# A change to a kernel

A Trainium2 kernel in Tile for eight cores. Each change is traced through the code before it is run; then its result is given, and at the end why.

## The inputs

From the reference program:

~~~python
kernel_name = 'mk_vit_tower_d1_tok_img768_r4_1c338b'
~~~

The reference program's inputs, by name, type and shape, before any split over the cores:

~~~text
x: bfloat16 [32, 3, 96, 96]
L0_tok_ln1_w: bfloat16 [768]
L0_tok_ln1_b: bfloat16 [768]
L0_tok_W: bfloat16 [768, 192]
L0_tok_b: bfloat16 [192]
L0_tok_ln2_w: bfloat16 [192]
L0_tok_ln2_b: bfloat16 [192]
L0_tok_cls: bfloat16 [1, 192]
L0_tok_pos: bfloat16 [37, 192]
L0_attn_A_re: bfloat16 [192, 64]
L0_attn_A_im: bfloat16 [192, 64]
L0_attn_B_mat: bfloat16 [192, 64]
L0_attn_C_mat: bfloat16 [192, 64]
L0_attn_delta: bfloat16 [192]
L0_ffn_gate_weight: bfloat16 [16, 192]
L0_ffn_Wg: bfloat16 [16, 768, 192]
L0_ffn_Wu: bfloat16 [16, 768, 192]
L0_ffn_Wd: bfloat16 [16, 192, 768]
L0_ffn_Ws_g: bfloat16 [384, 192]
L0_ffn_Ws_u: bfloat16 [384, 192]
L0_ffn_Ws_d: bfloat16 [192, 384]
~~~

## The kernel

This version passes the check below.

~~~python
import contextlib
import ml_dtypes
import numpy as np
from concourse import bass, mybir
BF = mybir.dt.bfloat16
FP = mybir.dt.float32
ALU = mybir.AluOpType
AF = mybir.ActivationFunctionType
ALL = [list(range(8))]
P = 128
D = 192
H = 96
ROWS = 74
TOK = 148
NT = 8 * TOK
CAP = 148
NF = 37
EPS = 1e-5
def input_shard_spec():
    ax = ("core_a", "core_b", "hbm")
    return {
        "x": (ax, None, None, None),
        "L0_attn_A_re": (ax, None),
        "L0_attn_A_im": (ax, None),
        "L0_attn_B_mat": (ax, None),
        "L0_attn_C_mat": (ax, None),
        "L0_attn_delta": (ax,),
        "L0_ffn_Wg": (ax, None, None),
        "L0_ffn_Wu": (ax, None, None),
        "L0_ffn_Wd": (ax, None, None),
    }
class Packed:
    def __init__(self):
        self.parts, self.at, self.n = [], {}, 0
    def add(self, name, a):
        a = np.asarray(a, np.float32)
        rows = a.shape[0]
        flat = a.reshape(rows, -1)
        full = np.zeros((P, flat.shape[1]), np.float32)
        full[:rows] = flat
        if full.shape[1] % 2:
            full = np.concatenate([full, np.zeros((P, 1), np.float32)], 1)
        self.at[name] = (rows, self.n, flat.shape[1])
        self.parts.append(full)
        self.n += full.shape[1]
    def array(self, dtype):
        return np.ascontiguousarray(np.concatenate(self.parts, 1).astype(dtype))
def build_constants():
    early, dft, late, fp, pick = Packed(), Packed(), Packed(), Packed(), Packed()
    early.add("ident", np.eye(P))
    half = np.zeros((P, 4))
    half[:64, 0] = half[64:, 1] = 1
    half[:64, 2] = half[64:, 3] = -1
    early.add("half", half)
    f = np.arange(NF)
    L = 2 * NF - 1
    fwd = np.zeros((ROWS, 2, 111))
    inv = np.zeros((111, 2, ROWS))
    fk3 = np.zeros((126, 3, 111))
    w = np.where(f == 0, 1.0, 2.0) / L
    for t in range(NF):
        ang = 2 * np.pi * ((f * t) % L) / L
        cos, sin = np.cos(ang), np.sin(ang)
        for e in range(2):
            r = e * NF + t
            fwd[r, e] = np.concatenate([cos - sin, -sin, cos])
            inv[:, e, r] = np.concatenate([w * (cos - sin), -w * cos, -w * sin])
        for i in range(3):
            fk3[i * 42 + t, i] = np.concatenate([cos, cos - sin, -sin - cos])
    dft.add("fwd", fwd)
    dft.add("inv", inv)
    dft.add("fk3", fk3)
    rep = np.arange(P) % 64
    ex = np.arange(P) // 64
    step = [2.0 / 64 ** (k + 1) for k in range(3)]
    late.add("blk", (ex[:, None] == ex[None, :]).astype(np.float32))
    late.add("tri", np.triu(np.ones((P, P)), 1))
    late.add("iota", np.tile(np.arange(1, CAP + 1), (P, 1)))
    late.add("emask", np.stack([np.stack([(ex == 0) * s, (ex == 1) * s], 1) for s in step], 1))
    e2 = np.zeros((98, 2))
    e2[96, 0] = e2[97, 1] = 1
    late.add("e2", e2)
    slot = np.full((P, 3), -7.0)
    slot[:, 0] = slot[:, 1] = np.arange(1, P + 1)
    for p in range(64):
        if p % 32 < CAP - P:
            slot[p, 2] = P + 1 + p % 32
    fp.add("slot", slot)
    sel = np.zeros((P, 144))
    sel[np.arange(P), 64 + np.arange(P) % 16] = 1
    late.add("sel", sel)
    hs = np.zeros((ROWS, 2, 2, 80))
    for tok in range(TOK):
        hs[tok % ROWS, tok // ROWS, tok % 2, 16 * (tok % 10 // 2) + tok // 10] = 1
    late.add("hs", hs)
    pick.add("erow", np.stack([ex == 0, ex == 0, ex == 1, ex == 1]))
    mult = np.concatenate([np.arange(6), 6 * np.arange(7)])
    fp.add("odd", -(np.arange(32) % 2.0)[:, None])
    fp.add("mult", np.tile(mult, (P, 1)))
    reset = np.ones((4, 10))
    reset[:, 0] = 0
    fp.add("reset", np.tile(reset.reshape(1, -1), (P, 1)))
    fp.add("thr0", (-1 + rep * step[0])[:, None])
    for k in range(2):
        fp.add("c%d" % k, (rep * step[k + 1] - step[k] - rep * step[k])[:, None])
    return early, dft, late, fp, pick, step
EARLY, DFT, LATE, FPC, PICK, STEP = build_constants()
def kernel(tc, ins, outs):
    nc = tc.nc
    ET = mybir.EngineType
    ins = {k: v[tuple(slice(None) for _ in v.shape)] for k, v in ins.items()}
    out = outs[0][:, :, :]
    V, S, G, T, SP = nc.vector, nc.scalar, nc.gpsimd, nc.tensor, nc.sync
    early_d = nc.inline_tensor(EARLY.array(ml_dtypes.bfloat16), name="c_early")
    dft_d = nc.inline_tensor(DFT.array(ml_dtypes.bfloat16), name="c_dft")
    late_d = nc.inline_tensor(LATE.array(ml_dtypes.bfloat16), name="c_late")
    fp_d = nc.inline_tensor(FPC.array(np.float32), name="c_fp")
    pick_d = nc.inline_tensor(PICK.array(ml_dtypes.bfloat16)[0:4], name="c_pick")
    XW = D + 2
    x2_pad = nc.dram_tensor("x2_all", [8, 160, D], BF)[:, :, :]
    x2_all = x2_pad[:, 0:TOK, :].rearrange("r (j p) f -> r j p f", j=2)
    sc_pad = nc.dram_tensor("sc_all", [8, 160, 32], BF)[:, :, :]
    sc_all = sc_pad[:, 0:TOK, :].rearrange("r (j p) f -> r j p f", j=2)
    q_d = nc.dram_tensor("q_d", [20, P], BF)[:, :]
    gpid = G.partition_id()
    with tc.sbuf_pool(name="sb", bufs=1) as sb, contextlib.ExitStack() as stack, \
            tc.manual_schedule(engines={ET.PE, ET.Activation, ET.DVE, ET.SP, ET.Pool}):
        def st(name, shape, dt=FP):
            return sb.tile(shape, dt, name=name)
        def const(tile, packed, name):
            rows, at, n = packed.at[name]
            return tile[0:rows, at:at + n]
        S.preload_act_table_set("silu_and_others")
        X = [st("X%d" % j, [36, 16, 6, 16], BF) for j in range(2)]
        def load_x(j):
            SP.dma_start(out=X[j][:].rearrange("p a b c -> p (a b c)"), in_=ins["x"][2 * j:2 * j + 2].rearrange("b c (nh ph) w -> (b c nh) (ph w)", ph=16))
        def load_abcd(eng, k):
            eng.dma_start(out=abcd[:, k, :], in_=ins[names[k]].rearrange("(i a) n -> i (a n)", a=2))
        load_x(0)
        ce = st("ce", [P, EARLY.n], BF)
        SP.dma_start(out=ce[:], in_=early_d[:, :])
        load_x(1)
        abcd = st("abcd", [12, 4, P], BF)
        names = ["L0_attn_A_re", "L0_attn_A_im", "L0_attn_B_mat", "L0_attn_C_mat"]
        dl = st("dl", [12, 2], BF)
        W = st("W", [P, 2, 3, D], BF)
        wb = st("wb", [P, 2, 2, 3], BF)
        cf = st("cf", [P, FPC.n], FP)
        b0 = st("b0", [1, D], BF)
        SP.dma_start(out=dl[:], in_=ins["L0_attn_delta"].rearrange("(i a) -> i a", a=2))
        load_abcd(SP, 0)
        SP.dma_start(out=W[:].rearrange("p h c d -> p h (c d)"), in_=ins["L0_tok_W"].rearrange("(h p c) d -> p h (c d)", h=2, c=3))
        G.dma_start(out=cf[:], in_=fp_d[:, :])
        for k in (1, 2, 3):
            load_abcd(G, k)
        for k, nm in ((0, "w"), (1, "b")):
            G.dma_start(out=wb[:, k], in_=ins["L0_tok_ln1_" + nm].rearrange("(h p c) -> p h c", h=2, c=3))
        G.dma_start(out=b0[:], in_=ins["L0_tok_b"].unsqueeze(0))
        w2 = st("w2", [ROWS, D], BF)
        b2 = st("b2", [ROWS, D], BF)
        pos = st("pos", [ROWS, D], BF)
        SP.dma_start(out=w2[:], in_=ins["L0_tok_ln2_w"].unsqueeze(0).broadcast_to([ROWS, D]))
        SP.dma_start(out=pos[:], in_=ins["L0_tok_pos"].unsqueeze(0).broadcast_to([2, NF, D]))
        for e in range(2):
            SP.dma_start(out=b2[e * NF + 1:(e + 1) * NF, :], in_=ins["L0_tok_ln2_b"].unsqueeze(0).broadcast_to([NF - 1, D]))
        SP.dma_start(out=b2[0:NF + 1:NF, :], in_=ins["L0_tok_cls"].broadcast_to([2, D]))
        Wsg = st("Wsg", [P, 3, D], BF)
        Wsu = st("Wsu", [P, 3, D], BF)
        Wsd = st("Wsd", [96, 2, 384], BF)
        Wg = st("Wg", [P, 2, 6, D], BF)
        Wu = st("Wu", [P, 2, 6, D], BF)
        Wd = st("Wd", [96, 2, 2, 768], BF)
        cd = st("cd", [P, DFT.n], BF)
        SP.dma_start(out=cd[:], in_=dft_d[:, :])
        gw = st("gw", [16, D], BF)
        SP.dma_start(out=gw[:], in_=ins["L0_ffn_gate_weight"])
        SP.dma_start(out=Wg[:].rearrange("p e i d -> p e (i d)"), in_=ins["L0_ffn_Wg"].rearrange("e (p i) d -> p e (i d)", i=6))
        SP.dma_start(out=Wu[:].rearrange("p e i d -> p e (i d)"), in_=ins["L0_ffn_Wu"].rearrange("e (p i) d -> p e (i d)", i=6))
        SP.dma_start(out=Wsu[:], in_=ins["L0_ffn_Ws_u"].rearrange("(p i) d -> p i d", i=3))
        SP.dma_start(out=Wsg[:], in_=ins["L0_ffn_Ws_g"].rearrange("(p i) d -> p i d", i=3))
        cl = st("cl", [P, LATE.n], BF)
        cp = st("cp", [4, PICK.n], BF)
        SP.dma_start(out=cl[:], in_=late_d[:, :])
        SP.dma_start(out=cp[:], in_=pick_d[:, :])
        ident = const(ce, EARLY, "ident")
        half = const(ce, EARLY, "half")
        fwd = const(cd, DFT, "fwd").rearrange("p (e f) -> p e f", e=2)
        inv = const(cd, DFT, "inv").rearrange("p (e r) -> p e r", e=2)
        fk3 = const(cd, DFT, "fk3").rearrange("p (i f) -> p i f", i=3)
        low = st("low", [96, D + 32], BF)
        G.memset(low[:], -3.0)
        wsrc = st("wsrc", [P, 512], BF)
        V.memset(wsrc[:], 1.0)
        onesb = wsrc[:, 0:P]
        XT = [[st("XT%d%d" % (j, c), [P, ROWS, 2], BF) for c in range(3)] for j in range(2)]
        for j in range(2):
            for c in range(3):
                V.memset(XT[j][c][:, 0:ROWS:NF, :], 0.0)
        rows = st("rows", [33, TOK], BF)
        V.memset(rows[:], 0.0)
        epsc = st("epsc", [P, 2])
        V.memset(epsc[:, 0:1], EPS)
        V.memset(epsc[:, 1:2], EPS * EPS)
        wbl = st("wbl", [P, 6, 33], BF)
        V.memset(wbl[:], 0.0)
        e32 = st("e32", [1, 33], BF)
        V.memset(e32[:], 0.0)
        V.memset(e32[:, 32:33], 1.0)
        qb = st("qb", [P, P], BF)
        G.memset(qb[:], 0.0)
        zrow = st("zrow", [1, 2 * D], BF)
        V.memset(zrow[:], 0.0)
        x2 = st("x2", [ROWS, 2, D], BF)
        scr = st("scr", [ROWS, 2, 32], BF)
        xsc = st("xsc", [P, 10, 32], BF)
        xall = st("xall", [P, 10, XW], BF)
        ohT = st("ohT", [P, 3, 1280], BF)
        orow = st("orow", [P, 3, D], BF)
        def warm(n, cols=512):
            for _ in range(n):
                T.matmul(pfil[:, 0:cols], lhsT=onesb, rhs=wsrc[:, 0:cols], start=True, stop=True)
        WgT = st("WgT", [96, 2, 2, 6, P], BF)
        WuT = st("WuT", [96, 2, 2, 6, P], BF)
        WdT = st("WdT", [P, 2, 6, D], BF)
        WsgT = st("WsgT", [96, 2, 3, P], BF)
        WsuT = st("WsuT", [96, 2, 3, P], BF)
        WsdT = st("WsdT", [P, 3, D], BF)
        ash = st("ash", [P, 3, 2, 5, 16], BF)
        sgs, ups = st("sgs", [P, 3, 160], BF), st("ups", [P, 3, 160], BF)
        h1 = st("h1", [ROWS, 2, D])
        h1s = st("h1s", [ROWS, 2, 2, D], BF)
        sent = st("sent", [32, TOK], BF)
        recv = st("recv", [4, 8, TOK], BF)
        pfp = stack.enter_context(tc.psum_pool(name="pfill", bufs=1))
        pfil = pfp.tile([P, 512], FP, name="pfil")
        hs = const(cl, LATE, "hs").rearrange("p (j o n) -> p j o n", j=2, o=2)
        def residual(o):
            for j in range(2):
                for k in range(2):
                    T.matmul(pfil[0:80, o * D:(o + 1) * D], lhsT=hs[:, j, o, :], rhs=h1s[:, j, k, :], start=False, stop=False)
        pa = stack.enter_context(tc.psum_pool(name="pa", bufs=3))
        def psa(name, dt=FP):
            return pa.tile([P, 512 if dt == FP else 1024], dt, name=name, tag="psa")
        with tc.psum_pool(name="p1", bufs=4) as pp:
            def ps(name, dt=FP):
                return pp.tile([P, 512 if dt == FP else 1024], dt, name=name, tag="ps")
            def flip_weight(which, e, h, copy=None, ps=psa):
                pt = ps("pt%s%d%d" % (which, e, h), BF)
                if which in "gu":
                    src, dst = (Wg, WgT) if which == "g" else (Wu, WuT)
                    for i in range(6):
                        T.transpose(out=pt[0:96, i * P:(i + 1) * P], in_=src[:, e, i, h * 96:(h + 1) * 96], identity=ident)
                    pair = dst[:, h, e], pt[0:96, 0:768].rearrange("p (i f) -> p i f", i=6)
                else:
                    for ii in range(3):
                        for hh in range(2):
                            T.transpose(out=pt[:, ii * D + hh * 96:ii * D + hh * 96 + 96], in_=Wd[:, e, hh, 3 * h + ii::6], identity=ident[0:96, 0:96])
                    pair = WdT[:, e, 3 * h:3 * h + 3, :], pt[:, 0:576].rearrange("p (i d) -> p i d", i=3)
                return copy(*pair) if copy else pair
            def flip_shared(src, dst, nm, copy=None, ps=psa):
                pt = ps("pt" + nm, BF)
                if nm == "sd":
                    for i in range(3):
                        for h in range(2):
                            T.transpose(out=pt[:, i * D + h * 96:i * D + h * 96 + 96], in_=Wsd[:, h, i::3], identity=ident[0:96, 0:96])
                    pair = WsdT[:], pt[:, 0:576].rearrange("p (i d) -> p i d", i=3)
                else:
                    for h in range(2):
                        for i in range(3):
                            T.transpose(out=pt[0:96, (h * 3 + i) * P:(h * 3 + i + 1) * P], in_=src[:, i, h * 96:(h + 1) * 96], identity=ident)
                    pair = dst[:], pt[0:96, 0:768].rearrange("p (h i f) -> p h i f", h=2, i=3)
                return copy(*pair) if copy else pair
            warm(5)
            tp = ps("tpABC", BF)
            pd = ps("pdel")
            prm = st("prm", [P, 5, 12])
            dlb = st("dlb", [12, 2, 64], BF)
            pxt0, XR = [], []
            for j in range(2):
                XR.append(st("XR%d" % j, [36, 6, 16, 16], BF))
            V.tensor_copy(XR[0][:], X[0][:].rearrange("p ph nw pw -> p nw ph pw"))
            V.tensor_copy(dlb[:], dl[:].unsqueeze(2).broadcast_to([12, 2, 64]))
            V.tensor_copy(XR[1][:], X[1][:].rearrange("p ph nw pw -> p nw ph pw"))
            def patches(j):
                pxt0.append(ps("pxt0%d" % j, BF))
                XRf = XR[j][:].rearrange("p nw ph pw -> p (nw ph pw)")
                for s in range(12):
                    T.transpose(out=pxt0[j][:, s * 36:(s + 1) * 36], in_=XRf[:, s * P:(s + 1) * P], identity=ident[0:36, 0:36])
            patches(0)
            T.matmul(pd[:, 0:12], lhsT=dlb[:].rearrange("p a n -> p (a n)"), rhs=ident[0:12, 0:12], start=True, stop=True)
            for k in (1, 0):
                T.transpose(out=tp[:, k * 12:(k + 1) * 12], in_=abcd[:, k, :], identity=ident[0:12, 0:12])
            warm(1, 128)
            patches(1)
            warm(1)
            def spread(copy, j, c):
                pv = pxt0[j][:, 0:432].rearrange("p (s b c n) -> p c b n s", s=12, b=2, c=3)
                copy(XT[j][c][:].rearrange("p (b t) h -> p b (t h)", b=2)[:, :, 2:74].rearrange("p b (n s) -> p b n s", n=6), pv[:, c])
            S.copy(prm[:, 4, :], pd[:, 0:12])
            S.copy(prm[:, 0:2, :], tp[:, 0:24].rearrange("p (k i) -> p k i", k=2))
            tp2 = ps("tpC", BF)
            for k in (2, 3):
                T.transpose(out=tp2[:, k * 12:(k + 1) * 12], in_=abcd[:, k, :], identity=ident[0:12, 0:12])
            for c in range(3):
                spread(S.copy, 1, c)
            mult = const(cf, FPC, "mult")
            dA = st("dA", [P, 2, 12])
            argr = st("argr", [P, 12, 13])
            ang = st("ang", [P, 2, 12, 13])
            angk = st("angk", [P, 2, 12, 13])
            w1f = st("w1f", [P, 6])
            Wp = st("Wp", [P, 6, D], BF)
            Wv = W[:].rearrange("p h c d -> p (h c) d")
            X2 = [[st("X2%d%d" % (j, c), [P, ROWS, 2], BF) for c in range(3)] for j in range(2)]
            def scale_w(k):
                V.tensor_scalar(Wp[:, k, :], Wv[:, k, :], w1f[:, k:k + 1], None, ALU.mult)
            mb = mult.unsqueeze(1).broadcast_to([P, 12, 13])
            V.scalar_tensor_tensor(dA[:, 1], prm[:, 1, :], float(1 / (2 * np.pi)), prm[:, 4, :], ALU.mult, ALU.mult)
            V.tensor_tensor(dA[:, 0], prm[:, 0, :], prm[:, 4, :], ALU.mult)
            V.tensor_tensor(ang[:, 0], dA[:, 1, :].unsqueeze(2).broadcast_to([P, 12, 13]), mb, ALU.mult)
            spread(V.tensor_copy, 0, 0)
            V.tensor_scalar(ang[:, 1], ang[:, 0], 0.25, None, ALU.add)
            spread(V.tensor_copy, 0, 1)
            V.tensor_scalar(angk[:], ang[:], 12582912.0, 12582912.0, ALU.add, ALU.subtract)
            spread(V.tensor_copy, 0, 2)
            V.tensor_tensor(ang[:], ang[:], angk[:], ALU.subtract)
            V.tensor_copy(w1f[:], wb[:, 0].rearrange("p h c -> p (h c)"))
            for k, to in ((0, 0), (1, 32)):
                V.tensor_copy(wbl[:, :, to], wb[:, k].rearrange("p h c -> p (h c)"))
            cw = st("cw", [P, 12, 12])
            a_re, a_im, b_m, c_m = (prm[:, k, :] for k in range(4))
            t = [cw[:, k, :] for k in range(12)]
            G.tensor_tensor(argr[:], dA[:, 0, :].unsqueeze(2).broadcast_to([P, 12, 13]), mb, ALU.mult)
            G.tensor_tensor(t[1], a_re, a_re, ALU.mult)
            G.tensor_tensor(t[2], a_im, a_im, ALU.mult)
            G.tensor_tensor(t[1], t[1], t[2], ALU.add)
            for c in range(3):
                S.activation(X2[1][c][:], XT[1][c][:], AF.Square)
            S.copy(prm[:, 2:4, :], tp2[:, 24:48].rearrange("p (k i) -> p k i", k=2))
            sc_ = st("sincos", [P, 2, 12, 13])
            S.activation(sc_[:], ang[:], AF.Sin, scale=6.283185)
            S.preload_act_table_set("natural_log_exp_and_others")
            for k in range(6):
                scale_w(k)
            V.reciprocal(t[1], t[1])
            for c in range(3):
                G.tensor_tensor(X2[0][c][:], XT[0][c][:], XT[0][c][:], ALU.mult)
            negmu = st("negmu", [1, TOK])
            musq = st("musq", [1, TOK])
            varr = st("varr", [1, TOK])
            lnv = st("lnv", [1, TOK])
            csb = st("csb", [33, D], BF)
            mag = st("mag", [P, 12, 13])
            pr1, pr2, pcb, pe = ps("pr1"), ps("pr2"), ps("pcb"), ps("pe")
            py = [ps("py0"), ps("py1")]
            def colsum(dst, j, src):
                for k in range(6):
                    T.matmul(dst[0:1, j * ROWS:(j + 1) * ROWS], lhsT=onesb[:, 0:1], rhs=src[j][k % 3][:, :, k // 3], start=k == 0, stop=k == 5)
            def embed(j):
                for k in range(6):
                    T.matmul(py[j][0:ROWS, 0:D], lhsT=XT[j][k % 3][:, :, k // 3], rhs=Wp[:, k, :], start=k == 0, stop=False)
            for j in (1, 0):
                colsum(pr1, j, XT)
            colsum(pr2, 1, X2)
            G.tensor_tensor(t[3], b_m, c_m, ALU.mult)
            G.tensor_tensor(t[3], t[3], t[1], ALU.mult)
            G.tensor_tensor(t[4], a_re, t[3], ALU.mult)
            G.tensor_tensor(t[5], a_im, t[3], ALU.mult)
            for k in range(6):
                T.matmul(pcb[0:33, 0:D], lhsT=wbl[:, k, :], rhs=Wv[:, k, :], start=k == 0, stop=False)
            T.matmul(pcb[0:33, 0:D], lhsT=e32[:], rhs=b0[:], start=False, stop=True)
            colsum(pr2, 0, X2)
            V.tensor_scalar(negmu[:], pr1[0:1, 0:TOK], -1.0 / 768, None, ALU.mult)
            V.tensor_tensor(musq[:], negmu[:], negmu[:], ALU.mult)
            V.tensor_copy(rows[0:1, :], negmu[:])
            S.activation(mag[:], argr[:], AF.Exp)
            zz = st("zz", [P, 2, 12, 13])
            V.tensor_tensor(zz[:], sc_[:], mag[:].unsqueeze(1).broadcast_to([P, 2, 12, 13]), ALU.mult)
            V.scalar_tensor_tensor(varr[:], pr2[0:1, 0:TOK], 1.0 / 768, musq[:], ALU.mult, ALU.subtract)
            for j in range(2):
                embed(j)
            S.copy(csb[:], pcb[0:33, 0:D])
            S.activation(lnv[:], varr[:], AF.Ln, bias=epsc[0:1, 0:1])
            rv4 = rows[32:33, :].rearrange("p (b t) -> p b t", b=4)[:, :, 1:NF]
            S.activation(rv4, lnv[:].rearrange("p (b t) -> p b t", b=4)[:, :, 1:NF], AF.Exp, scale=0.5)
            for j in range(2):
                T.matmul(pe[0:ROWS, j:j + 1], lhsT=varr[:, j * ROWS:(j + 1) * ROWS], rhs=epsc[0:1, 0:1], start=True, stop=True)
            for j in range(2):
                js = slice(j * ROWS, (j + 1) * ROWS)
                T.matmul(py[j][0:ROWS, 0:D], lhsT=rows[:, js], rhs=csb[:], start=False, stop=True)
            pcol = st("pcol", [ROWS, 2])
            S.activation(pcol[:], pe[0:ROWS, 0:2], AF.Identity, bias=epsc[0:ROWS, 1:2])
            addt = st("addt", [ROWS, D])
            G.tensor_tensor(addt[:], pos[:], b2[:], ALU.add)
            zi, zr = zz[:, 0, :, 1], zz[:, 1, :, 1]
            V.scalar_tensor_tensor(t[6], zr, -1.0, t[4], ALU.add, ALU.mult)
            V.tensor_tensor(t[7], zi, t[5], ALU.mult)
            V.tensor_tensor(t[8], zi, t[4], ALU.mult)
            V.scalar_tensor_tensor(t[9], zr, -1.0, t[5], ALU.add, ALU.mult)
            V.tensor_tensor(t[6], t[6], t[7], ALU.add)
            V.tensor_tensor(t[8], t[8], t[9], ALU.subtract)
            za = zz[:, :, :, 6:13]
            ca = st("ca", [P, 2, 12, 7])
            cb = st("cb", [P, 2, 12, 7])
            V.tensor_tensor(ca[:], za, t[6].unsqueeze(1).unsqueeze(3).broadcast_to([P, 2, 12, 7]), ALU.mult)
            V.tensor_tensor(cb[:], za, t[8].unsqueeze(1).unsqueeze(3).broadcast_to([P, 2, 12, 7]), ALU.mult)
            ap = st("ap", [P, 2, 12, 7])
            V.tensor_tensor(ap[:, 0], ca[:, 0], cb[:, 1], ALU.add)
            V.tensor_tensor(ap[:, 1], ca[:, 1], cb[:, 0], ALU.subtract)
            tt = [st("tt1", [P, 12, 7, 6], BF), st("tt2", [P, 12, 7, 6], BF)]
            def outer(eng, k):
                s = 1 - k
                eng.tensor_tensor(tt[k][:], ap[:, s].unsqueeze(3).broadcast_to([P, 12, 7, 6]),
                                  zz[:, s, :, 0:6].unsqueeze(2).broadcast_to([P, 12, 7, 6]), ALU.mult)
            outer(G, 1)
            outer(G, 0)
            G.memset(orow[:, 2, :], 0.0)
            lnb = st("lnb", [ROWS, 4, 2])
            def stats(n, srcs):
                bs = [st("bs%d%d" % (n, j), [ROWS, 6]) for j in range(2)]
                mv = [st("mv%d%d" % (n, j), [ROWS, 2]) for j in range(2)]
                for j in range(2):
                    V.bn_stats(bs[j][:], srcs[j])
                for j in range(2):
                    V.bn_aggr(mv[j][:], bs[j][:])
                return mv
            def rstd(n, j, mv, bias):
                rs = st("rs%d%d" % (n, j), [ROWS, 1])
                S.activation(lnb[:, n, j:j + 1], mv[:, 1:2], AF.Ln, bias=bias)
                S.activation(rs[:], lnb[:, n, j:j + 1], AF.Exp, scale=-0.5)
                return rs
            zh = st("zh", [ROWS, 2, D])
            h0 = st("h0", [ROWS, 2, D])
            mv2, rs2 = stats(0, [py[j][0:ROWS, 0:D] for j in range(2)]), []
            for j in range(2):
                rs2.append(rstd(0, j, mv2[j], pcol[:, j:j + 1]))
            for j in range(2):
                V.scalar_tensor_tensor(zh[:, j], py[j][0:ROWS, 0:D], mv2[j][:, 0:1], w2[:], ALU.subtract, ALU.mult)
            u = st("u", [ROWS, 2, D], BF)
            for j in range(2):
                V.scalar_tensor_tensor(h0[:, j], zh[:, j], rs2[j][:], addt[:], ALU.mult, ALU.add)
            flip_weight("g", 0, 0, S.copy)
            u00 = flip_weight("u", 0, 0)
            pk = ps("pk")
            T.matmul(pk[0:126, 0:8], lhsT=zrow[:, 0:126], rhs=zrow[:, 0:8], start=True, stop=False)
            for k in (1, 0):
                for g in range(4):
                    T.matmul(pk[0:126, 2 * g:2 * g + 2], lhsT=tt[k][:].rearrange("p i a b -> p (i a b)")[:, 126 * g:126 * g + 126],
                             rhs=half[:, 2 * k:2 * k + 2], start=False, stop=k == 0 and g == 3)
            kmine = st("kmine", [126, 8], BF)
            S.copy(kmine[:], pk[0:126, 0:8])
            kall = st("kall", [126, 8, 8], BF)
            with tc.collective(replica_groups=ALL, shared_outs=[kall[:]], sems=1, stream="k") as cc:
                inc = cc.remote_dma_broadcast_einops(kall[:], kmine[:], remote_sem=cc.sems[0], repeat="R p f -> S p R f")
                cc.wait_inc(cc.sems[0], inc, acquire=[kall[:]])
            G.memset(Wd[0:1, 0, 0, 0:2], 0.0)
            SP.dma_start(out=Wd[:].rearrange("p e h f -> p (e h) f"), in_=ins["L0_ffn_Wd"].rearrange("e (h p) f -> p (e h) f", h=2))
            SP.dma_start(out=Wsd[:], in_=ins["L0_ffn_Ws_d"].rearrange("(h p) f -> p h f", h=2))
            G.dma_start(out=x2_pad[:, TOK:160, :], in_=low[:, 0:D])
            G.dma_start(out=sc_pad[:, TOK:160, :], in_=low[:, D:D + 32])
            G.memset(ohT[64:P, 2, :], 0.0)
            G.memset(sgs[:, :, TOK:160], 0.0)
            G.memset(ups[:, :, TOK:160], 0.0)
            mv3, rs3 = stats(1, [h0[:, j] for j in range(2)]), []
            for j in range(2):
                rs3.append(rstd(1, j, mv3[j], epsc[0:ROWS, 0:1]))
            pgt = ps("pgt", BF)
            for h in range(2):
                T.transpose(out=pgt[0:96, h * 16:(h + 1) * 16], in_=gw[:, h * 96:(h + 1) * 96], identity=ident[0:16, 0:16])
            g01 = flip_weight("g", 0, 1)
            u01 = flip_weight("u", 0, 1)
            gts = st("gts", [96, 2, 16, 2], BF)
            S.copy(gts[:], pgt[0:96, 0:32].rearrange("p (h e) -> p h e", h=2).unsqueeze(3).broadcast_to([96, 2, 16, 2]))
            pkf = ps("pkf")
            for i in range(3):
                T.matmul(pkf[0:111, 64 * i:64 * i + 64], lhsT=fk3[:, i, :], rhs=kall[:].rearrange("p r f -> p (r f)"), start=True, stop=True)
            kf = st("kf", [111, D], BF)
            S.copy(kf[:].rearrange("p (g i a) -> p i g a", i=3, a=2), pkf[0:111, 0:D].rearrange("p (i g a) -> p i g a", i=3, a=2))
            S.copy(*u00)
            S.copy(*g01)
            S.copy(*u01)
            pu = [ps("pu0"), ps("pu1")]
            for j in range(2):
                V.tensor_scalar(u[:, j], h0[:, j], mv3[j][:, 0:1], rs3[j][:], ALU.subtract, ALU.mult)
                for e in range(2):
                    T.matmul(pu[j][0:111, e * D:(e + 1) * D], lhsT=fwd[:, e, :], rhs=u[:, j, :], start=True, stop=True)
            Y = st("Y", [111, 2, 2, D], BF)
            pi = [ps("pi0"), ps("pi1")]
            for j in range(2):
                V.tensor_tensor(Y[:, j], pu[j][0:111, 0:2 * D].rearrange("p (e d) -> p e d", e=2), kf[:].unsqueeze(1).broadcast_to([111, 2, D]), ALU.mult)
                for e in range(2):
                    T.matmul(pi[j][0:ROWS, 0:D], lhsT=inv[:, e, :], rhs=Y[:, j, e, :], start=e == 0, stop=e == 1)
            for j in range(2):
                V.tensor_tensor(h1[:, j], h0[:, j], pi[j][0:ROWS, 0:D], ALU.add)
            mv4, rs4 = stats(2, [h1[:, j] for j in range(2)]), []
            for j in range(2):
                rs4.append(rstd(2, j, mv4[j], epsc[0:ROWS, 0:1]))
            S.preload_act_table_set("silu_and_others")
            G.tensor_copy(h1s[:, :, 0], h1[:])
            G.tensor_tensor(h1s[:, :, 1], h1[:], h1s[:, :, 0], ALU.subtract)
            for j in range(2):
                V.tensor_scalar(x2[:, j], h1[:, j], mv4[j][:, 0:1], rs4[j][:], ALU.subtract, ALU.mult)
            with tc.collective(replica_groups=ALL, shared_outs=[x2_all], sems=1, stream="x2") as cc:
                inc = cc.remote_dma_broadcast_einops(x2_all, x2[:], remote_sem=cc.sems[0], repeat="R p j f -> S R j p f")
                cc.wait_inc(cc.sems[0], inc, acquire=[x2_all])
            late_copies = [flip_shared(Wsu, WsuT, "su"), flip_shared(Wsg, WsgT, "sg"), warm(1, 256), flip_shared(Wsd, WsdT, "sd", ps=ps), flip_weight("d", 0, 0, ps=ps)]
            xt = st("xt", [96, 2, 2, ROWS], BF)
            pxt = ps("pxt", BF)
            for j in range(2):
                for h in range(2):
                    o = (h * 2 + j) * ROWS
                    T.transpose(out=pxt[0:96, o:o + ROWS], in_=x2[:, j, h * 96:(h + 1) * 96], identity=ident[0:ROWS, 0:ROWS])
            V.tensor_copy(xt[:], pxt[0:96, 0:4 * ROWS].rearrange("p (h j r) -> p h j r", h=2, j=2))
            V.tensor_copy(*late_copies[3])
            V.tensor_copy(*late_copies[4])
            xtf = xt[:].rearrange("p h j r -> p h (j r)")
            pg = ps("pg")
            for h in range(2):
                T.matmul(pg[0:32, 0:TOK], lhsT=gts[:, h].rearrange("p e k -> p (e k)"), rhs=xtf[:, h, :], start=h == 0, stop=h == 1)
            th = st("th", [32, TOK])
            thh = st("thh", [32, TOK], BF)
            S.activation(thh[:], pg[0:32, 0:TOK], AF.Tanh, scale=0.5)
            S.activation(th[:], pg[0:32, 0:TOK], AF.Tanh, scale=0.5)
            V.scalar_tensor_tensor(sent[:], thh[:], const(cf, FPC, "odd"), th[:], ALU.mult, ALU.add)
            with tc.collective(replica_groups=ALL, shared_outs=[recv[:]], sems=1, stream="th") as cc:
                inc = cc.remote_dma_broadcast_einops(recv[:], sent[:], remote_sem=cc.sems[0], rearrange="R (S e) f -> S e R f")
                cc.wait_inc(cc.sems[0], inc, acquire=[recv[:]])
            for k in (0, 1):
                S.copy(*late_copies[k])
            T.matmul(pfil[0:80, 0:2 * D], lhsT=zrow[:, 0:80], rhs=zrow[:, 0:2 * D], start=True, stop=False)
            residual(0)
            flip_weight("u", 1, 0, S.copy)
            pst = ps("pst", BF)
            for j in range(2):
                T.transpose(out=pst[0:ROWS, j * 32:(j + 1) * 32], in_=sent[:, j * ROWS:(j + 1) * ROWS], identity=ident[0:32, 0:32])
            residual(1)
            V.tensor_copy(scr[:], pst[0:ROWS, 0:64].rearrange("p (j c) -> p j c", j=2))
            with tc.collective(replica_groups=ALL, shared_outs=[sc_all], sems=1, stream="sc") as cc:
                inc = cc.remote_dma_broadcast_einops(sc_all, scr[:], remote_sem=cc.sems[0], repeat="R p j f -> S R j p f")
                cc.wait_inc(cc.sems[0], inc, acquire=[sc_all])
            SP.dma_start(out=xsc[:], in_=sc_pad.rearrange("r (q i) f -> (r q) i f", i=10))
            for k in range(2):
                SP.dma_start(out=xall[k * 64:(k + 1) * 64, :, 0:D], in_=x2_pad[4 * k:4 * k + 4].rearrange("r (q i) f -> (r q) i f", i=10))
        blk, tri, iota = (const(cl, LATE, n) for n in ("blk", "tri", "iota"))
        emask = const(cl, LATE, "emask").rearrange("p (k e) -> p k e", k=3)
        with tc.psum_pool(name="pn", bufs=1) as psn:
            pn = psn.tile([P, 512], FP, name="pn")
            ps = psa
            with tc.psum_pool(name="prows", bufs=1) as prw:
                ND = 672
                NA = NT - ND
                srow = [prw.tile([P, 1024], FP, name="srow0"), prw.tile([P, 512], FP, name="srow1")]
                erow = const(cp, PICK, "erow")
                at = 0
                while at < NT:
                    r, off = divmod(at, TOK)
                    g, col = (0, at) if at < ND else (1, at - ND)
                    n = min((r + 1) * TOK - at, 512 - col % 512, (ND if g == 0 else NT) - at)
                    T.matmul(srow[g][:, col:col + n], lhsT=erow, rhs=recv[:, r, off:off + n], start=True, stop=True)
                    at += n
                junk = st("junk", [P, ND], BF)
                junka = st("junka", [P, NA], BF)
                thr = const(cf, FPC, "thr0")
                def shared_up(k):
                    wt, dst = ((WsgT, sgs), (WsuT, ups))[k]
                    pd_ = ps("psh%d" % k)
                    for i in range(3):
                        for h in range(2):
                            T.matmul(pd_[:, i * TOK:(i + 1) * TOK], lhsT=wt[:, h, i, :], rhs=xtf[:, h, :], start=h == 0, stop=h == 1)
                    S.activation(dst[:, :, 0:TOK], pd_[:, 0:3 * TOK].rearrange("p (i t) -> p i t", i=3), (AF.Silu, AF.Copy)[k])
                def fill(cols=256, dst=pn):
                    T.matmul(dst[:, 512 - cols:512], lhsT=onesb, rhs=wsrc[:, 0:cols], start=True, stop=True)
                def shared_mul(i):
                    gv, uv = (x[:, i].rearrange("p (r s o) -> p o s r", s=5, o=2) for x in (sgs, ups))
                    G.tensor_tensor(ash[:, i], gv, uv, ALU.mult)
                def first():
                    flip_weight("g", 1, 1, S.copy)
                def second():
                    shared_up(0)
                    shared_up(1)
                def third():
                    dcp.append(flip_weight("d", 0, 1))
                    flip_weight("u", 1, 1, S.copy)
                    dcp.append(flip_weight("d", 1, 0))
                    fill(512)
                dcp = []
                extra = [first, second, third]
                indbs = []
                for k in range(3):
                    if k == 2:
                        shared_mul(0)
                        sT = st("sT", [P, 2, 10])
                        sv = xsc[:, :, bass.ds(gpid * 4, 4)].rearrange("p i (e k) -> p e i k", k=2)
                        G.tensor_tensor(sT[:], sv[:, :, :, 0], sv[:, :, :, 1], ALU.add)
                        shared_mul(1)
                        shared_mul(2)
                        for e in range(2):
                            G.tensor_scalar(xall[:, :, D + e], sT[:, e], 0.5, 0.5, ALU.mult, ALU.add)
                    cnt, sga = st("cnt%d" % k, [P, 1]), st("sga%d" % k, [P, 1])
                    V.tensor_scalar(junk[:], srow[0][:, 0:ND], thr, -(CAP - NA / 2.0), ALU.is_ge, ALU.add, accum_out=cnt[:])
                    S.activation(junka[:], srow[1][:, 0:NA], AF.Sign, scale=-1.0, bias=thr, accum_out=sga[:])
                    extra[k]()
                    if k < 2:
                        ind = st("ind%d" % k, [P, 1], BF)
                        V.scalar_tensor_tensor(ind[:], sga[:], 0.5, cnt[:], ALU.mult, ALU.is_le)
                        T.matmul(pn[:, k:k + 1], lhsT=blk, rhs=ind[:], start=True, stop=True)
                        qk = st("qk%d" % k, [P, 1])
                        G.tensor_tensor(qk[:], thr, const(cf, FPC, "c%d" % k), ALU.add)
                        nx = st("thr%d" % (k + 1), [P, 1])
                        V.scalar_tensor_tensor(nx[:], pn[:, k:k + 1], STEP[k], qk[:], ALU.mult, ALU.add)
                        thr = nx[:]
                        indb = st("indb%d" % k, [P, 2], BF)
                        G.tensor_tensor(indb[:], ind[:].broadcast_to([P, 2]), emask[:, k], ALU.mult)
                        indbs.append(indb)
                    else:
                        ind = st("ind%d" % k, [P, 1])
                        indb = st("indb%d" % k, [P, 2], BF)
                        V.scalar_tensor_tensor(ind[:], sga[:], 0.5, cnt[:], ALU.mult, ALU.is_le)
                        V.tensor_scalar(indb[:], emask[:, k], ind[:], None, ALU.mult)
                        indbs.append(indb)
                        for kk in range(3):
                            T.matmul(pn[:, 8:10], lhsT=onesb, rhs=indbs[kk][:], start=kk == 0, stop=kk == 2)
                        V.tensor_copy(*dcp[0])
                        S.copy(*dcp[1])
            with tc.psum_pool(name="pf1", bufs=1) as pf1, tc.psum_pool(name="p3", bufs=2) as pb:
                pots = [pf1.tile([P, 512], FP, name="pf1"), pfil]
                def psb(name, dt=FP):
                    return pb.tile([P, 512 if dt == FP else 1024], dt, name=name, tag="psb")
                base = st("base", [80, 2, D])
                def shared_down(o):
                    for i in range(3):
                        T.matmul(pfil[0:80, o * D:(o + 1) * D], lhsT=ash[:, i, o].rearrange("p s r -> p (s r)"), rhs=WsdT[:, i, :], start=False, stop=o == 1 and i == 2)
                flip_weight("g", 1, 0, S.copy, psb)
                flip_weight("d", 1, 1, S.copy)
                mk = st("mk", [P, 2, 2, 10], BF)
                ge = st("ge", [P, 2, 10], BF)
                tot = pn[:, 8:10].unsqueeze(2).broadcast_to([P, 2, 10])
                lowest = -1.0 - STEP[0] - STEP[1]
                V.scalar_tensor_tensor(mk[:, 0], tot, lowest, sT[:], ALU.add, ALU.is_lt)
                V.scalar_tensor_tensor(ge[:], tot, lowest - STEP[2], sT[:], ALU.add, ALU.is_le)
                V.tensor_tensor(mk[:, 1], ge[:], mk[:, 0], ALU.subtract)
                scn = st("scn", [P, 4, 10], BF)
                V.tensor_tensor_scan(scn[:].rearrange("p s i -> p (s i)"), const(cf, FPC, "reset"), mk[:].rearrange("p k e i -> p (k e i)"), 0.0, ALU.mult, ALU.add)
                T.matmul(pn[:, 16:20], lhsT=tri, rhs=scn[:, :, 9], start=True, stop=False)
                T.matmul(pn[:, 18:20], lhsT=onesb, rhs=scn[:, 0:2, 9], start=False, stop=True)
                shared_down(0)
                shared_down(1)
                pf_ = st("pfx", [P, 4, 10])
                V.tensor_tensor(pf_[:], scn[:], pn[:, 16:20].unsqueeze(2).broadcast_to([P, 4, 10]), ALU.add)
                V.tensor_tensor(pf_[:], pf_[:], mk[:].rearrange("p k e i -> p (k e) i"), ALU.mult)
                qq = st("qq", [P, 2, 10])
                V.tensor_tensor(qq[:], pf_[:, 0:2], pf_[:, 2:4], ALU.add)
                G.tensor_copy(qb[:, 0:20], qq[:].rearrange("p e i -> p (e i)"))
                pqt = ps("pqt", BF)
                qt = st("qt", [20, P], BF)
                qrow = st("qrow", [P, 3, 1280], BF)
                act = st("act", [P, 2, 6, CAP], BF)
                sgc = st("sgc", [P, 4])
                main, tail = slice(0, P), slice(P, CAP)
                pups, sges = {}, {}
                def up_mm(e, k):
                    banks = {(0, 0): (ps, psb), (0, 1): (psb, ps), (1, 0): (ps, ps), (1, 1): (psb, psb)}[e, k]
                    pups[e, k] = banks[0]("peg%d%d" % (e, k)), banks[1]("peu%d%d" % (e, k))
                    for wt, pd_ in zip((WgT, WuT), pups[e, k]):
                        for ii in range(3):
                            for h in range(2):
                                T.matmul(pd_[:, ii * CAP:(ii + 1) * CAP], lhsT=wt[:, h, e, 3 * k + ii, :], rhs=xg[0:96, e, h, :], start=h == 0, stop=h == 1)
                slot = const(cf, FPC, "slot")
                def place(k):
                    m = P if k < 2 else 64
                    V.tensor_scalar(ohT[0:m, k, :], qrow[0:m, k, :], slot[0:m, k:k + 1], None, ALU.is_equal)
                def up_act(e, k, part=None):
                    pg_, pu_ = pups[e, k]
                    if part is not True:
                        sges[e, k] = st("sge%d%d" % (e, k), [P, 3 * CAP], BF)
                        S.activation(sges[e, k][:], pg_[:, 0:3 * CAP], AF.Silu)
                    if part is not False:
                        if e == 1:
                            place(k)
                        V.tensor_tensor(act[:, e, 3 * k:3 * k + 3, :].rearrange("p i c -> p (i c)"), sges[e, k][:], pu_[:, 0:3 * CAP], ALU.mult)
                def down_mm(e):
                    po = (ps, psb)[e]("po%d" % e)
                    for i in range(6):
                        T.matmul(po[:, 0:D], lhsT=act[:, e, i, main], rhs=WdT[:, e, i, :], start=i == 0, stop=i == 5)
                    return po
                def down_tail(e):
                    tl = slice(32 * e, 32 * e + CAP - P)
                    for i in range(6):
                        T.matmul(pots[e][tl, 32:32 + D], lhsT=act[:, e, i, tail], rhs=WdT[:, e, i, :], start=i == 0, stop=i == 5)
                    V.tensor_scalar(orow[tl, 2, :], pots[e][tl, 32:32 + D], sgc[tl, 2:3], None, ALU.mult)
                oh = st("oh", [P, 10, 2, CAP], BF)
                xg = st("xg", [98, 2, 2, CAP], BF)
                e2 = const(cl, LATE, "e2")
                pxgs = [None, None]
                pooled = [(0, 8), (0, 9), (1, 9), (1, 8)]
                def one_hot(eng, e, i):
                    eng.tensor_scalar(oh[:, i, e, :], iota, qq[:, e, i:i + 1], None, ALU.is_equal)
                def gather(e, part):
                    if part[0] == 0:
                        pxgs[e] = [(psb, ps)[e]("pxg%d%d" % (e, h)) for h in range(2)]
                    for i in part:
                        for h in range(2):
                            m = 96 + 2 * h
                            T.matmul(pxgs[e][h][0:m, 0:CAP], lhsT=xall[:, i, h * 96:h * 96 + m], rhs=oh[:, i, e, :], start=i == 0, stop=i == 9)
                    if part[-1] == 9:
                        V.tensor_copy(xg[0:96, e, 0, :], pxgs[e][0][0:96, 0:CAP])
                        S.copy(xg[:, e, 1, :], pxgs[e][1][0:98, 0:CAP])
                for e, i in pooled:
                    one_hot(G, e, i)
                base1 = st("base1", [16, 2, D])
                bparts = [st("bpart%d" % k, [80, 2, D], BF) for k in range(2)]
                def slot_rows():
                    T.transpose(out=pqt[:, 0:P], in_=qb[:], identity=ident)
                    S.copy(qt[:], pqt[0:20, 0:P])
                    SP.dma_start(out=q_d, in_=qt[:])
                    for e in range(2):
                        SP.dma_start(out=qrow[:, e, :], in_=q_d[10 * e:10 * e + 10].rearrange("a p -> (a p)").unsqueeze(0).broadcast_to([P, 1280]))
                    SP.dma_start(out=qrow[0:64, 2, :], in_=q_d.rearrange("(e i) p -> e (i p)", e=2).unsqueeze(1).broadcast_to([2, 32, 1280]))
                    S.copy(base[:], pfil[0:80, 0:2 * D].rearrange("p (o f) -> p o f", o=2))
                    SP.dma_start(out=base1[:], in_=base[16:32])
                    S.copy(bparts[0][:], base[:])
                for e, n in ((0, 8), (1, 4)):
                    for i in range(n):
                        one_hot(V, e, i)
                gather(0, range(2))
                slot_rows()
                gather(0, range(2, 10))
                for i in range(4, 8):
                    one_hot(V, 1, i)
                gather(1, range(3))
                up_mm(0, 0)
                up_act(0, 0, False)
                gather(1, range(3, 10))
                up_mm(0, 1)
                up_act(0, 0, True)
                up_act(0, 1)
                up_mm(1, 0)
                up_act(1, 0)
                up_mm(1, 1)
                up_act(1, 1)
                po = down_mm(0)
                for e in range(2):
                    T.matmul(pn[:, 24 + e:25 + e], lhsT=xg[96:98, e, 1, main], rhs=e2[96:98, e:e + 1], start=True, stop=True)
                    T.matmul(pn[32 * e:32 * e + CAP - P, 26:27], lhsT=xg[96:98, e, 1, tail], rhs=e2[96:98, e:e + 1], start=True, stop=True)
                S.copy(sgc[:, 0:2], pn[:, 24:26])
                for e in range(2):
                    tl = slice(32 * e, 32 * e + CAP - P)
                    S.copy(sgc[tl, 2:3], pn[tl, 26:27])
                S.mul(orow[:, 0, :], po[:, 0:D], sgc[:, 0:1])
                place(2)
                down_tail(0)
                down_tail(1)
                V.tensor_tensor(bparts[1][:], base[:], bparts[0][:], ALU.subtract)
                po = down_mm(1)
                S.mul(orow[:, 1, :], po[:, 0:D], sgc[:, 1:2])
                groups = [[0, 1], [2, 3], [4, 5], [6, 7], [8], [9]]
                where = {i: (gi, a) for gi, grp in enumerate(groups) for a, i in enumerate(grp)}
                yps, rvs = [], []
                for gi, grp in enumerate(groups):
                    yps.append(st("yp%d" % gi, [P, len(grp), D], BF))
                    rvs.append(st("rv%d" % gi, [P, len(grp), D], BF))
                with tc.collective(replica_groups=ALL, shared_outs=[r[:] for r in rvs], sems=6, stream="y") as cc:
                    incs = []
                    pts = {}
                    def back(i, ks):
                        gi, a = where[i]
                        if a == 0 and ks[0] == 0:
                            pts[gi] = (psb if gi in (1, 3, 5) else ps)("pyo%d" % i)
                        for k in ks:
                            T.matmul(pts[gi][:, a * D:(a + 1) * D], lhsT=ohT[:, k, i * P:(i + 1) * P], rhs=orow[:, k, :], start=k == 0, stop=k == 1)
                    ahead = (0, 2, 4)
                    for k in (0, 2):
                        for i in ahead:
                            back(i, [k])
                    for gi, grp in enumerate(groups):
                        yp = yps[gi]
                        for i in grp:
                            back(i, [1] if i in ahead else [0, 2, 1])
                        (S.copy if gi in (1, 3, 5) else V.tensor_copy)(yp[:].rearrange("p i d -> p (i d)"), pts[gi][:, 0:len(grp) * D])
                        incs.append(cc.remote_dma_broadcast_einops(rvs[gi][:].rearrange("p i d -> p (i d)"), yp[:].rearrange("p i d -> p (i d)"),
                                                                   remote_sem=cc.sems[gi], rearrange="R (S p) f -> S (R p) f"))
                    for gi in range(6):
                        cc.wait_inc(cc.sems[gi], incs[gi], acquire=[rvs[gi][:]])
                sel = const(cl, LATE, "sel")
                fin = st("fin", [80, 2, 2 * D], BF)
                fall = st("fall", [80, 8, 4 * D], BF)
                spots = [slice(32 * (b // 2), 32 * (b // 2) + 15) for b in range(5)]
                part = [fall[spots[b], :, 2 * D * (b % 2):2 * D * (b % 2) + 2 * D] for b in range(5)]
                with tc.collective(replica_groups=ALL, shared_outs=part, sems=5, stream="fin") as cc:
                    incs = []
                    reds = [(ps, psb)[b % 2]("red%d" % b) for b in range(5)]
                    def reduce(b, more):
                        for o in range(2):
                            gi, a = where[2 * b + o]
                            T.matmul(reds[b][0:80, o * D:(o + 1) * D], lhsT=sel[:, 64 - 32 * (b // 2):144 - 32 * (b // 2)], rhs=rvs[gi][:, a, :], start=not more, stop=not more or o == 1)
                    for b in range(5):
                        if b == 2:
                            for k in range(2):
                                T.matmul(reds[3][0:80, 0:2 * D], lhsT=ident[0:80, 16:96], rhs=bparts[k][:].rearrange("p o f -> p (o f)"), start=k == 0, stop=False)
                        reduce(b, b == 3)
                        dst, got = fin[spots[b], b % 2], reds[b][spots[b], 0:2 * D]
                        if b == 3:
                            S.copy(dst, got)
                        else:
                            add = base1[0:15] if b == 1 else base[spots[b]]
                            V.tensor_tensor(dst, got, add.rearrange("p o f -> p (o f)"), ALU.add)
                        incs.append(cc.remote_dma_broadcast_einops(part[b], dst, remote_sem=cc.sems[b], repeat="R p f -> S p R f"))
                    for b in range(5):
                        cc.wait_inc(cc.sems[b], incs[b], acquire=[part[b]])
                for k, (at, n, rows) in enumerate(((0, 4, 15), (4, 2, 15), (6, 2, 15), (8, 2, 14))):
                    dst = bass.AP(outs[0], D * at, [[10 * D, rows], [TOK * D, 8], [1, n * D]])
                    lo, c = 32 * (at // 4), at % 4 * D
                    (SP, S)[k % 2].dma_start(out=dst, in_=fall[lo:lo + rows, :, c:c + n * D])
~~~

## The check

Each version is built for the chip and then run in the instruction-level simulator with its race detector on. The run must end, and the outputs must be finite and agree with the reference within bounds. A version can fail by a data race, a semaphore race, a deadlock, NaN or inf, wrong values, a read of memory that it has not written, or a refusal by the build. The simulator fills memory that was never written with NaN and refuses most reads of bytes that still belong to an earlier tile. Tile gives a tile its slot at its first write; tiles of one tag take their slots in the order in which the code first writes them, while other ready work may be reordered; a deadlock over slots is found when the kernel is built. The race detector takes semaphore waits and drains, with what follows from them, as order. Queue order serves between TensorE's matmuls and transposes, except in the row-tile case below; on another engine it does not order a compute instruction's write after an earlier compute instruction's read, whatever the distance. It also counts as data races, when nothing orders them, two engines on one PSUM bank and 32-partition quadrant, reads included; two matmuls from different row tiles of one tiling mode into one bank and quadrant; and two Pool instructions in which different Q7 cores both read or both write the same 16 partitions, the cores being counted from each operand's start partition. A wait on an engine's compute instruction covers its earlier compute instructions. Most reads of SBUF or PSUM bytes last written under another tensor's name are refused, padding included.

## Change 1, to the kernel above

~~~diff
--- before.py
+++ after.py
@@ -121,6 +121,7 @@
     x2_all = x2_pad[:, 0:TOK, :].rearrange("r (j p) f -> r j p f", j=2)
     sc_pad = nc.dram_tensor("sc_all", [8, 160, 32], BF)[:, :, :]
     sc_all = sc_pad[:, 0:TOK, :].rearrange("r (j p) f -> r j p f", j=2)
+    sg_d = nc.dram_tensor("sg_d", [2, 160], BF)[:, :]
     q_d = nc.dram_tensor("q_d", [20, P], BF)[:, :]
     gpid = G.partition_id()
     with tc.sbuf_pool(name="sb", bufs=1) as sb, contextlib.ExitStack() as stack, \
@@ -655,6 +656,7 @@
                 qt = st("qt", [20, P], BF)
                 qrow = st("qrow", [P, 3, 1280], BF)
                 act = st("act", [P, 2, 6, CAP], BF)
+                sgb = st("sgb", [P, 4], BF)
                 sgc = st("sgc", [P, 4])
                 main, tail = slice(0, P), slice(P, CAP)
                 pups, sges = {}, {}
@@ -705,6 +707,11 @@
                     if part[-1] == 9:
                         V.tensor_copy(xg[0:96, e, 0, :], pxgs[e][0][0:96, 0:CAP])
                         S.copy(xg[:, e, 1, :], pxgs[e][1][0:98, 0:CAP])
+                        SP.dma_start(out=sg_d[e:e + 1, 0:CAP], in_=xg[96 + e:97 + e, e, 1, :])
+                        if e == 1:
+                            SP.dma_start(out=sgb[:, 0:2], in_=sg_d[:, main].rearrange("e c -> c e"))
+                            for t in range(2):
+                                SP.dma_start(out=sgb[32 * t:32 * t + CAP - P, 2:3], in_=sg_d[t, P:CAP].unsqueeze(1))
                 for e, i in pooled:
                     one_hot(G, e, i)
                 base1 = st("base1", [16, 2, D])
@@ -739,13 +746,10 @@
                 up_mm(1, 1)
                 up_act(1, 1)
                 po = down_mm(0)
-                for e in range(2):
-                    T.matmul(pn[:, 24 + e:25 + e], lhsT=xg[96:98, e, 1, main], rhs=e2[96:98, e:e + 1], start=True, stop=True)
-                    T.matmul(pn[32 * e:32 * e + CAP - P, 26:27], lhsT=xg[96:98, e, 1, tail], rhs=e2[96:98, e:e + 1], start=True, stop=True)
-                S.copy(sgc[:, 0:2], pn[:, 24:26])
+                S.copy(sgc[:, 0:2], sgb[:, 0:2])
                 for e in range(2):
                     tl = slice(32 * e, 32 * e + CAP - P)
-                    S.copy(sgc[tl, 2:3], pn[tl, 26:27])
+                    S.copy(sgc[tl, 2:3], sgb[tl, 2:3])
                 S.mul(orow[:, 0, :], po[:, 0:D], sgc[:, 0:1])
                 place(2)
                 down_tail(0)
@@ -807,7 +811,7 @@
                         incs.append(cc.remote_dma_broadcast_einops(part[b], dst, remote_sem=cc.sems[b], repeat="R p f -> S p R f"))
                     for b in range(5):
                         cc.wait_inc(cc.sems[b], incs[b], acquire=[part[b]])
-                for k, (at, n, rows) in enumerate(((0, 4, 15), (4, 2, 15), (6, 2, 15), (8, 2, 14))):
+                for k, (at, n, rows) in enumerate(((0, 2, 15), (2, 2, 15), (4, 4, 15), (8, 2, 14))):
                     dst = bass.AP(outs[0], D * at, [[10 * D, rows], [TOK * D, 8], [1, n * D]])
                     lo, c = 32 * (at // 4), at % 4 * D
                     (SP, S)[k % 2].dma_start(out=dst, in_=fall[lo:lo + rows, :, c:c + n * D])
~~~

### Trace

1. The diff, hunk by hunk.
- Hunk 1 adds the DRAM tensor `sg_d`, [2, 160] bf16.
- Hunk 2 adds the SBUF tile `sgb`, [P, 4] bf16, 8 bytes per partition.
- Hunk 3 adds SP DMAs at the end of `gather`. Each expert's row of `xg` goes to `sg_d`; for e = 1, `sgb` columns 0:2 and two 20-row pieces of column 2 are then loaded.
- Hunk 4 removes four matmuls into `pn` columns 24 to 26 and makes `sgc` copy from `sgb`.
- Hunk 5 splits the output stores as (0,2,15), (2,2,15), (4,4,15), (8,2,14).

2. Does the DMA pick the row that the matmul picked? The old operand was `lhsT=xg[96:98, e, 1, main]` with `rhs=e2[96:98, e:e + 1]`. The constants say `e2[96, 0] = e2[97, 1] = 1`, so the product was row 96 for e = 0 and row 97 for e = 1. The new source is `xg[96 + e:97 + e, e, 1, :]`: row 96 with e = 0, row 97 with e = 1. Same rows.

3. Are those rows written first? For h = 1, `m = 96 + 2 * h` = 98, and the lhsT columns are 96:194 of `xall`, whose columns 192 and 193 are the gates written by `G.tensor_scalar(xall[:, :, D + e], ...)`. Then `S.copy(xg[:, e, 1, :], pxgs[e][1][0:98, 0:CAP])` writes all 98 rows and 148 columns. The DMA stands directly after it in the trace, so Tile records the read after write and gives SP a wait on the ScalarE copy. All bytes read carry the name `xg` and are written.

4. When does each trip run? `gather(0, range(2))` ends at 1: no tail branch. `gather(0, range(2, 10))` ends at 9: row 0 of `sg_d` is stored. `gather(1, range(3))` ends at 2: none. `gather(1, range(3, 10))` ends at 9: row 1 is stored, then the three loads. So both rows are stored before any load in trace order.

5. Are loads of `sg_d` covered? `sg_d[:, main]` reads columns 0:128 of rows 0 and 1; `sg_d[t, P:CAP]` reads 128:148. The stores write 0:148. Columns 148:160 are neither written nor read, so no unwritten byte is met.

6. Is the store ordered before the load? The Trainium skill's DMA page says two DMAs on one queue are not ordered in completion, and a dependent one needs the first's semaphore. Sharing SP therefore proves nothing. Here Tile must emit that wait from its access history. `sg_d` is made as `nc.dram_tensor(...)[:, :]` exactly like `q_d`, whose store `SP.dma_start(out=q_d, in_=qt[:])` is followed by loads from `q_d` on SP with no explicit wait in the text. The tracking covering one covers the other: a load overlapping two recorded writes takes a wait on each.

7. Shapes. `sg_d[:, main].rearrange("e c -> c e")` is [128, 2] with steps 1 and 160; the destination `sgb[:, 0:2]` is [128, 2]. Element (c, e) is gate e of slot c, which is what `pn[:, 24 + e]` held at partition c. `sg_d[t, P:CAP].unsqueeze(1)` is [20, 1]; the destination for t = 0 is partitions 0:20, for t = 1 partitions 32:52, column 2. That agrees with `pn[32 * e:32 * e + CAP - P, 26:27]`.

8. Is a source with a strided last dimension legal? The DMA page calls it one descriptor per element, so 256 two-byte descriptors, far under 65,535 per engine. Partitions sit in dim 0 of the SBUF side, as required. Whether the builder demands an explicit permission for a strided last dimension is not in the printed lines, and none of the passing DMAs plainly has this form; this stays a residual risk rather than a finding.

9. Types. The DMAs are bf16 to bf16, so there is no cast, which HWDGE lacks. `S.copy(sgc[:, 0:2], sgb[:, 0:2])` reads bf16 SBUF and writes fp32 SBUF. The old matmul of a bf16 gate by 1 plus 0 gave the same number, provided the unselected row was finite. Values are unchanged.

10. Is every byte of `sgb` that is read written? Columns 0:2 on all 128 partitions: yes. Column 2 is read only on `tl` = 0:20 and 32:52: yes. Column 3 is not read. The three destinations do not overlap.

11. Deadlock? SP reaches the new DMAs after the `slot_rows` DMAs. These wait on `qt`, which needs `pqt` and the ScalarE copy, all issued before `gather(0, range(2, 10))`, and `base1` waits on `S.copy(base[:], ...)`, also earlier. The row stores wait on ScalarE copies already ahead in that queue. ScalarE later waits at `sgc` for `sgb`; nothing SP holds at that point needs a later ScalarE instruction. The `y` collective comes afterwards. No cycle.

12. What did the removed block order? The four matmuls made TensorE wait for the `xg` copies, but `up_mm(1, 0)` already reads `xg[0:96, 1, h]`. Their `pn` writes and the ScalarE reads of `pn` vanish together. Remaining `pn` readers are earlier Vector instructions. `S.mul(orow[:, 0, :], ..., sgc[:, 0:1])` follows the `sgc` copy on ScalarE and `down_tail` reads `sgc[tl, 2:3]` on VectorE; both are tile dependencies that Tile tracks. `pots[1]` is `pfil`; its earlier reader `S.copy(base[:], pfil...)` is a tracked access, independent of the removed matmuls. No tag loses or gains an allocation.

13. The stores. at = 0: lo = 0, c = 0, columns 0:384, which is part 0. at = 2: lo = 0, c = 384, columns 384:768, part 1. at = 4: lo = 32, c = 0, n = 4, columns 0:768, parts 2 and 3 on rows 32:47. at = 8: lo = 64, c = 0, columns 0:384, part 4. Last tokens: row 14 with at = 4 gives 144 to 147, in range; at = 8 uses 14 rows, ending at 130 + 9 = 139. Rows 14 with at = 0 and 2 give 140 to 143. All 148 tokens are stored once, disjointly, and all five parts were acquired by `cc.wait_inc`.

14. Space: 8 bytes more in SBUF before padding; too small to matter.

15. Weighing. No fault follows from the printed lines. The riskiest new access is the load of `sgb` through `sg_d`, closed by tracking of DRAM accesses as for `q_d`; the strided source leaves a modest chance of a build refusal. The forecast is a pass.

Verdict before the run: it passes the check (chance of passing: 77 in 100).

### Result

The version passed the check.

## Why change 1 passed

A near version produced NaN or inf:

~~~text
concourse.bass_interp.WorkerFailure: Worker process crashed during simulation: 1 (exit code 1), 2 (exit code 1), 3 (exit code 1), 4 (exit code 1), 5 (exit code 1), 6 (exit code 1), 7 (exit code 1), 8 (exit code 1)
Worker 1 raised bass_rust.NonfiniteError: sg_d has 24 nan elements, 37.5%
(The other workers' errors are in this exception's `raised`, and on stderr.)
~~~

From that version to this one:

~~~diff
--- before.py
+++ after.py
@@ -711,5 +711,6 @@
                         if e == 1:
                             SP.dma_start(out=sgb[:, 0:2], in_=sg_d[:, main].rearrange("e c -> c e"))
-                            SP.dma_start(out=sgb[0:64, 2:3], in_=sg_d[:, P:P + 32].unsqueeze(2))
+                            for t in range(2):
+                                SP.dma_start(out=sgb[32 * t:32 * t + CAP - P, 2:3], in_=sg_d[t, P:CAP].unsqueeze(1))
                 for e, i in pooled:
                     one_hot(G, e, i)
@@ -747,5 +748,7 @@
                 po = down_mm(0)
                 S.copy(sgc[:, 0:2], sgb[:, 0:2])
-                S.copy(sgc[:, 2:3], sgb[:, 2:3])
+                for e in range(2):
+                    tl = slice(32 * e, 32 * e + CAP - P)
+                    S.copy(sgc[tl, 2:3], sgb[tl, 2:3])
                 S.mul(orow[:, 0, :], po[:, 0:D], sgc[:, 0:1])
                 place(2)
~~~

The change sends each expert's gate row through `sg_d`, which is [2, 160], but `sg_d[e:e + 1, 0:CAP]` stores only columns 0:148. The easiest break is a load of the tail past column 148. The deciding rule comes from the check: DRAM never written holds NaN, and reading it fails.

The line that keeps the read inside is `in_=sg_d[t, P:CAP].unsqueeze(1)`, columns 128:148, exactly the 20 stored, landing on partitions 0:20 and 32:52. The near version read `sg_d[:, P:P + 32]`, columns 128:160 of two rows, 64 elements. Twelve per row were unwritten, so 24 of 64, or 37.5%, which is the message's count and share.

The second differing place matters too. `S.copy(sgc[:, 2:3], sgb[:, 2:3])` took 128 partitions where only 0:64 of that column had been loaded; partitions 64:128 would have been unwritten SBUF. The near run stopped before this, so that fault is not run. The loop over `tl` copies only the partitions the two loads fill, and `down_tail` reads `sgc[tl, 2:3]` on the same slices.

The stores precede the loads in the code, and Tile's dependency tracking makes the loads wait; that ordering, unlike queue order, is what the DMA page requires.

The trace in hindsight. Step 5 decided it: it counted the written columns 0:148 against the read ones and noted that 148:160 stay unread. Step 10 did the same for `sgb`, partitions 0:20 and 32:52. Recounted: three loads, 256 descriptors for the `sgb[:, 0:2]` load, and 148 tokens stored as 15 × 8 + 14 × 2. Step 6 rested on the likeness to `q_d` for the wait that Tile adds, and step 8 left open whether the builder takes a strided last dimension; the pass settles both for this build and the simulator.

To carry over. When values are moved through a DRAM buffer padded beyond what is stored, compare each load's column range, row by row, with the stored range, and each later on-chip copy's partitions with those that the loads fill.
